# A change to a kernel

A Trainium2 kernel in raw Bass. Each change is traced through the code before it is run; then its result is given, and at the end why.

## The inputs

From the reference program:

~~~python
kernel_name = 'mk_dlrm_tower_d1_rec_r8_0976c5'
~~~

The reference program's inputs, by name, type and shape:

~~~text
dense_ctx: float32 [512, 16]
ids: int32 [512, 27]
tbl_0: float32 [125000, 128]
tbl_1: float32 [1250, 128]
tbl_2: float32 [12500, 128]
tbl_3: float32 [1000, 128]
tbl_4: float32 [1250, 128]
tbl_5: float32 [1250, 128]
tbl_6: float32 [1000, 128]
tbl_7: float32 [1000, 128]
tbl_8: float32 [1000, 128]
tbl_9: float32 [1250, 128]
tbl_10: float32 [1250, 128]
tbl_11: float32 [12500, 128]
tbl_12: float32 [1000, 128]
tbl_13: float32 [1000, 128]
tbl_14: float32 [1250, 128]
tbl_15: float32 [1250, 128]
tbl_16: float32 [12500, 128]
tbl_17: float32 [1000, 128]
tbl_18: float32 [1000, 128]
tbl_19: float32 [12500, 128]
tbl_20: float32 [1250, 128]
tbl_21: float32 [1000, 128]
tbl_22: float32 [1250, 128]
tbl_23: float32 [1250, 128]
tbl_24: float32 [1000, 128]
tbl_25: float32 [1250, 128]
tbl_26: float32 [1000, 128]
W_top1: float32 [367, 512]
b_top1: float32 [512]
W_top2: float32 [512, 256]
b_top2: float32 [256]
W_top3: float32 [256, 1]
~~~

## The kernel

This version passes the check below.

~~~python
import concourse.bass as bass
from concourse import mybir
from contextlib import ExitStack
TABLES = 27
DIM = 128
BATCH = 512
DENSE = 16
H1 = 512
H2 = 256
PAIRS = TABLES * (TABLES - 1) // 2
CHUNKS = 8
ONEHOT = [3, 6, 7, 8, 12, 13, 17, 18, 21, 24]
GATHER = [f for f in range(TABLES) if f not in ONEHOT]
SLOTS = GATHER + ONEHOT
def pair_rows():
    order = []
    for k in range(1, (TABLES - 1) // 2 + 1):
        for i in range(TABLES):
            a, b = sorted((SLOTS[i], SLOTS[(i + k) % TABLES]))
            order.append(b * (b - 1) // 2 + a)
    return order
def dlrm_tower(nc, dense_ctx, ids, onehot_ids, smalls, tables, W1, b1, W2, b2, W3, out):
    fp32 = mybir.dt.float32
    fp32r = mybir.dt.float32r
    i32 = mybir.dt.int32
    ALU = mybir.AluOpType
    ACT = mybir.ActivationFunctionType
    P = 128
    TILES = BATCH // P
    SLOT = 32
    J = P // SLOT
    GRAMS = P // J
    GROUP = 4
    NGATHER, NONE = len(GATHER), len(ONEHOT)
    GROUPS = [list(range(f, min(f + GROUP, NGATHER))) for f in range(0, NGATHER, GROUP)]
    RING = 3
    HOTS = 3
    BY_DVE = 7
    BY_ACT = CHUNKS - BY_DVE
    ROW_TILES = 2
    NG = len(GROUPS)
    PER_BANK = GRAMS // 2
    REACH = (TABLES - 1) // 2
    KC = (PAIRS + DENSE + 1 + P - 1) // P
    KLAST = PAIRS + DENSE + 1 - (KC - 1) * P
    PER_U = GRAMS // (H1 // P)
    U1, U2 = H1 // P, H2 // P
    ctx = ExitStack()
    with ctx:
        def sb(name, shape, dt=fp32):
            return ctx.enter_context(nc.sbuf_tensor(name, shape, dt))
        def ps(name, shape):
            return ctx.enter_context(nc.psum_tensor(name, shape, fp32))
        def sem(name):
            return ctx.enter_context(nc.semaphore(name))
        idx = sb("idx", [P, TILES, TABLES], i32)
        rows = sb("rows", [P, ROW_TILES, NGATHER, DIM])
        spread = sb("spread", [P, RING, BATCH], i32)
        rowI = sb("rowI", [P, CHUNKS], i32)
        row_no = sb("row_no", [P, CHUNKS])
        row_neg = sb("row_neg", [P, CHUNKS])
        small = sb("small", [P, RING, CHUNKS, DIM])
        high = sb("high", [P, 2, CHUNKS, DIM], fp32r)
        low = sb("low", [P, 2, CHUNKS, DIM], fp32r)
        hot_dve = sb("hot_dve", [P, HOTS, BY_DVE, BATCH], fp32r)
        hot_act = sb("hot_act", [P, HOTS, BY_ACT, BATCH], fp32r)
        away = sb("away", [P, BY_ACT, BATCH])
        cols = sb("cols", [P, BATCH, SLOT])
        ident = sb("ident", [P, P])
        ones = sb("ones", [P, P])
        turned = sb("turned", [P, TABLES + REACH, SLOT])
        feat = sb("feat", [P, TILES, KC * P])
        featT = sb("featT", [P, KC, P])
        w1 = sb("w1", [P, KC, H1])
        w2 = sb("w2", [P, U1, H2])
        w3 = sb("w3", [P, U2])
        b2c = sb("b2c", [P, U2])
        h1 = sb("h1", [P, U1, P])
        h2 = sb("h2", [P, U2, P])
        y = sb("y", [1, BATCH])
        psT = [ps(f"psT{i}", [P, GROUP, P]) for i in range(2)]
        psG = [ps(f"psG{i}", [P, 2, 512]) for i in range(2)]
        psA = ps("psA", [P, 512])
        psH = ps("psH", [P, U1, P])
        LAST = TILES - 1
        def gram_ps(t, g):
            o = g % PER_BANK * TABLES
            return psG[t % 2][:, g // PER_BANK, o:o + TABLES]
        psZ = psH[:, 0:KC, :]
        psH2 = psA[:, 0:H2].rearrange("p (c b) -> p c b", c=U2)
        psY = psA[0:1, H2:H2 + P]
        def ps_lookup(i):
            return psG[1][:, i % 2, :]
        ids_in = sem("ids_in")
        dense_in = sem("dense_in")
        w1_in = sem("w1_in")
        w2_in = sem("w2_in")
        spread_in = [sem(f"spread_in{i}") for i in range(RING)]
        small_in = [sem(f"small_in{i}") for i in range(RING)]
        row_ids = sem("row_ids")
        row_nos = sem("row_nos")
        high_made = sem("high_made")
        low_made = sem("low_made")
        hot_made_dve = sem("hot_made_dve")
        hot_made_act = sem("hot_made_act")
        away_made = sem("away_made")
        looked_up = sem("looked_up")
        lookup_kept = sem("lookup_kept")
        gathered = [sem(f"gathered{g}") for g in range(NG)]
        ones_set = sem("ones_set")
        ident_set = sem("ident_set")
        pads_set = sem("pads_set")
        group_turned = sem("group_turned")
        group_kept_dve = sem("group_kept_dve")
        group_kept_act = sem("group_kept_act")
        gram_done = sem("gram_done")
        blocks_turned = sem("blocks_turned")
        pairs_packed = sem("pairs_packed")
        feat_turned = sem("feat_turned")
        feat_kept = sem("feat_kept")
        h1_done = sem("h1_done")
        h1_kept = sem("h1_kept")
        h2_done = sem("h2_done")
        h2_kept = sem("h2_kept")
        y_done = sem("y_done")
        y_kept = sem("y_kept")
        y_out = sem("y_out")
        block = ctx.enter_context(nc.Block())
        def hot(i, c):
            return hot_dve[:, i % HOTS, c, :] if c < BY_DVE else hot_act[:, i % HOTS, c - BY_DVE, :]
        WARM = 17
        AFTER = [[], [0], [1], [2], [], [3], [], [4], [], [5]]
        EARLY = 1
        def by_dve(t, g):
            q = t * NG + g
            return q >= NG + EARLY and (t, g) in ((1, 3), (2, 2), (2, 4), (3, 1), (3, 3))
        def moved(dve, t, g):
            return sum(by_dve(q // NG, q % NG) == dve for q in range(t * NG + g))
        @block.sync
        def _(sp):
            sp.dma_start(idx[:, :, :], ids.rearrange("(t p) f -> p t f", p=P)).then_inc(ids_in, 16)
            def load_small(i):
                sp.dma_start(spread[:, i % RING, :], onehot_ids[i:i + 1, :].partition_broadcast(P)
                             ).then_inc(spread_in[i % RING], 16)
                sp.dma_start(small[:, i % RING, :, :], smalls[:, i, :, :]
                             ).then_inc(small_in[i % RING], 16)
            for i in range(RING):
                load_small(i)
            sp.dma_start(feat[:, :, PAIRS:PAIRS + DENSE],
                         dense_ctx.rearrange("(t p) f -> p t f", p=P)).then_inc(dense_in, 16)
            sp.dma_start(w1[:, 0:KC - 1, :],
                         W1[0:(KC - 1) * P, :].rearrange("(c p) n -> p c n", p=P)).then_inc(w1_in, 16)
            sp.dma_start(w1[0:KLAST - 1, KC - 1, :], W1[(KC - 1) * P:PAIRS + DENSE, :]).then_inc(w1_in, 16)
            sp.dma_start(w1[KLAST - 1:KLAST, KC - 1, :], b1).then_inc(w1_in, 16)
            sp.dma_start(w2[:, :, :], W2.rearrange("(c p) n -> p c n", p=P)).then_inc(w2_in, 16)
            sp.dma_start(w3[:, :], W3).then_inc(w2_in, 16)
            sp.dma_start(b2c[:, :], b2).then_inc(w2_in, 16)
            for i in range(RING, NONE):
                sp.wait_ge(low_made, i - RING + 1)
                sp.wait_ge(hot_made_dve, (i - RING + 1) * BY_DVE)
                sp.wait_ge(hot_made_act, (i - RING + 1) * BY_ACT)
                load_small(i)
            sp.wait_ge(y_kept, TILES)
            sp.dma_start(out, y[0:1, :]).then_inc(y_out, 16)
            sp.wait_ge(y_out, 16)
        @block.gpsimd
        def _(pool):
            nc.gpsimd.memset(ones[:, :], 1.0).then_inc(ones_set, 1)
            pool.wait_ge(ones_set, 1)
            nc.gpsimd.affine_select(out=ident[:, :], in_=ones[:, :], compare_op=ALU.is_equal, fill=0.0,
                                    base=0, pattern=[[-1, P]], channel_multiplier=1).then_inc(ident_set, 1)
            nc.gpsimd.iota(rowI[:, :], pattern=[[1, CHUNKS]], base=0, channel_multiplier=CHUNKS
                           ).then_inc(row_ids, 1)
            pool.wait_ge(ids_in, 16)
            for t in range(TILES):
                for g, group in enumerate(GROUPS):
                    if t > 0:
                        pool.wait_ge(gathered[g], 16 * len(group) * t)
                    if t >= ROW_TILES:
                        pool.wait_ge(group_turned, (t - ROW_TILES) * NG + g + 1)
                    for s in group:
                        f = GATHER[s]
                        pool.indirect_dma_start(rows[:, t % ROW_TILES, s, :], None, tables[f],
                                                bass.IndirectOffsetOnAxis(ap=idx[:, t, f:f + 1], axis=0)
                                                ).then_inc(gathered[g], 16)
        @block.tensor
        def _(pe):
            def turn_group(t, g):
                group = GROUPS[g]
                pe.wait_ge(gathered[g], 16 * len(group) * (t + 1))
                last = max((q for q in range(t * NG + g) if q % NG % 2 == g % 2), default=-1)
                if last >= 0 and by_dve(last // NG, last % NG):
                    pe.wait_ge(group_kept_dve, moved(True, 0, last + 1))
                elif last >= 0:
                    pe.wait_ge(group_kept_act, moved(False, 0, last + 1))
                for i, f in enumerate(group):
                    last = nc.tensor.transpose(psT[g % 2][:, i, :], rows[:, t % ROW_TILES, f, :], ident[:, :])
                last.then_inc(group_turned, 1)
            def lookup(i):
                if i >= 2:
                    pe.wait_ge(lookup_kept, i - 1)
                pe.wait_ge(high_made, i + 1)
                for c in range(CHUNKS):
                    if c < BY_DVE:
                        pe.wait_ge(hot_made_dve, i * BY_DVE + c + 1)
                    else:
                        pe.wait_ge(hot_made_act, i * BY_ACT + c - BY_DVE + 1)
                    nc.tensor.matmul(ps_lookup(i), high[:, i % 2, c, :], hot(i, c), start=(c == 0), stop=False)
                pe.wait_ge(low_made, i + 1)
                for c in range(CHUNKS):
                    last = nc.tensor.matmul(ps_lookup(i), low[:, i % 2, c, :], hot(i, c), start=False,
                                            stop=(c == CHUNKS - 1))
                last.then_inc(looked_up, 1)
            def layer1(t, units):
                if units[0] == 0:
                    pe.wait_ge(feat_kept, t + 1)
                for u in units:
                    for c in range(KC):
                        k = P if c < KC - 1 else KLAST
                        last = nc.tensor.matmul(psH[:, u, :], w1[0:k, c, u * P:(u + 1) * P], featT[0:k, c, :],
                                                start=(c == 0), stop=(c == KC - 1))
                if units[-1] == U1 - 1:
                    last.then_inc(h1_done, 1)
            def gram_products(t):
                if t == 0:
                    pe.wait_ge(lookup_kept, NONE)
                if moved(True, t + 1, 0) > 0:
                    pe.wait_ge(group_kept_dve, moved(True, t + 1, 0))
                pe.wait_ge(group_kept_act, moved(False, t + 1, 0))
                if t >= 2:
                    pe.wait_ge(blocks_turned, t - 1)
                for g in range(GRAMS):
                    if 0 < t < LAST and g % PER_U == PER_U - 1:
                        layer1(t - 1, [g // PER_U])
                    for j in range(J):
                        b = t * P + g * J + j
                        last = nc.tensor.matmul(gram_ps(t, g)[j * SLOT:(j + 1) * SLOT, :],
                                                cols[:, b, 0:SLOT], cols[:, b, 0:TABLES], start=True, stop=True)
                last.then_inc(gram_done, 1)
            def turn_feat(t):
                pe.wait_ge(pairs_packed, t + 1)
                if t > 0:
                    pe.wait_ge(h1_kept, t)
                for c in range(KC):
                    last = nc.tensor.transpose(psZ[:, c, :], feat[:, t, c * P:(c + 1) * P], ident[:, :])
                last.then_inc(feat_turned, 1)
            def layer2(t):
                pe.wait_ge(h1_kept, t + 1)
                if t > 0:
                    pe.wait_ge(y_kept, t)
                for u in range(U2):
                    for c in range(U1):
                        last = nc.tensor.matmul(psH2[:, u, :], w2[:, c, u * P:(u + 1) * P], h1[:, c, :],
                                                start=(c == 0), stop=(c == U1 - 1))
                last.then_inc(h2_done, 1)
            def layer3(t):
                pe.wait_ge(h2_kept, t + 1)
                for c in range(U2):
                    last = nc.tensor.matmul(psY, w3[:, c:c + 1], h2[:, c, :], start=(c == 0), stop=(c == U2 - 1))
                last.then_inc(y_done, 1)
            pe.wait_ge(ident_set, 1)
            for _ in range(WARM):
                nc.tensor.matmul(ps_lookup(1)[:, 0:P], ident[:, :], ones[:, :], start=True, stop=True)
            for i in range(NONE):
                lookup(i)
                for q in AFTER[i]:
                    turn_group(q // NG, q % NG)
            pe.wait_ge(pads_set, 1)
            pe.wait_ge(dense_in, 16)
            pe.wait_ge(w1_in, 48)
            pe.wait_ge(w2_in, 48)
            gram_products(0)
            for g in range(EARLY, NG):
                turn_group(1, g)
            turn_feat(0)
            gram_products(1)
            turn_group(2, 0)
            turn_group(2, 1)
            layer2(0)
            for g in range(2, NG):
                turn_group(2, g)
            turn_feat(1)
            gram_products(2)
            layer3(0)
            turn_group(3, 0)
            turn_group(3, 1)
            turn_feat(2)
            layer2(1)
            turn_group(3, 2)
            layer1(2, range(U1))
            layer3(1)
            for g in range(3, NG):
                turn_group(3, g)
            gram_products(3)
            layer2(2)
            layer3(2)
            turn_feat(3)
            layer1(3, range(U1))
            layer2(3)
            layer3(3)
        def group_cols(t, g):
            group = GROUPS[g]
            return cols[:, t * P:(t + 1) * P, group[0]:group[0] + len(group)]
        def group_ps(g):
            return psT[g % 2][:, 0:len(GROUPS[g]), :].rearrange("p f b -> p b f")
        def blocks(t, m):
            return psG[t % 2][:, :, 0:PER_BANK * TABLES].rearrange(
                "p a (g m) -> p m a g", g=PER_BANK)[:, 0:m, :, :]
        @block.vector
        def _(dve):
            nc.vector.memset(cols[:, :, TABLES:SLOT], 0.0)
            nc.vector.memset(feat[:, :, PAIRS + DENSE:PAIRS + DENSE + 1], 1.0)
            nc.vector.memset(feat[:, :, PAIRS + DENSE + 1:KC * P], 0.0).then_inc(pads_set, 1)
            def keep_group(t, g):
                dve.wait_ge(group_turned, t * NG + g + 1)
                nc.vector.tensor_copy(group_cols(t, g), group_ps(g)).then_inc(group_kept_dve, 1)
            def keep_groups(t, groups):
                for g in groups:
                    if by_dve(t, g):
                        keep_group(t, g)
            def turn_blocks(t):
                dve.wait_ge(gram_done, t + 1)
                if t > 0:
                    dve.wait_ge(pairs_packed, t)
                nc.vector.transpose(turned[:, 0:TABLES, :].rearrange("p m n -> p (m n)"), blocks(t, TABLES))
                nc.vector.transpose(turned[:, TABLES:TABLES + REACH, :].rearrange("p m n -> p (m n)"),
                                    blocks(t, REACH)).then_inc(blocks_turned, 1)
            def keep_feat(t):
                dve.wait_ge(feat_turned, t + 1)
                if t > 0:
                    dve.wait_ge(h1_done, t)
                nc.vector.tensor_copy(featT[:, :, :], psZ).then_inc(feat_kept, 1)
            def keep_y(t):
                dve.wait_ge(y_done, t + 1)
                nc.vector.tensor_copy(y[0:1, t * P:(t + 1) * P], psY).then_inc(y_kept, 1)
            def split_low(i):
                dve.wait_ge(high_made, i + 1)
                if i >= 2:
                    dve.wait_ge(looked_up, i - 1)
                nc.vector.tensor_tensor(low[:, i % 2, :, :], small[:, i % RING, :, :],
                                        high[:, i % 2, :, :].bitcast(fp32), ALU.subtract
                                        ).then_inc(low_made, 1)
            def make_hot(i):
                dve.wait_ge(spread_in[i % RING], 16 * (i // RING + 1))
                if i >= HOTS:
                    dve.wait_ge(looked_up, i - HOTS + 1)
                for c in range(BY_DVE):
                    nc.vector.tensor_scalar(hot_dve[:, i % HOTS, c, :], spread[:, i % RING, :], row_no[:, c:c + 1],
                                            None, ALU.is_equal).then_inc(hot_made_dve, 1)
            dve.wait_ge(row_ids, 1)
            nc.vector.tensor_copy(row_no[:, :], rowI[:, :])
            nc.vector.tensor_scalar(row_neg[:, :], rowI[:, :], -1.0, None, ALU.mult).then_inc(row_nos, 1)
            dve.wait_ge(row_nos, 1)
            make_hot(0)
            split_low(0)
            for i in range(NONE):
                if i + 1 < NONE:
                    make_hot(i + 1)
                    split_low(i + 1)
                for q in AFTER[i]:
                    if by_dve(q // NG, q % NG):
                        keep_group(q // NG, q % NG)
            turn_blocks(0)
            keep_groups(1, range(EARLY, NG))
            keep_feat(0)
            turn_blocks(1)
            keep_groups(2, range(NG))
            keep_feat(1)
            turn_blocks(2)
            keep_y(0)
            keep_groups(3, (0, 1))
            keep_feat(2)
            keep_groups(3, (2,))
            keep_y(1)
            keep_groups(3, range(3, NG))
            turn_blocks(3)
            keep_y(2)
            keep_feat(3)
            keep_y(3)
        @block.scalar
        def _(act):
            def keep_group(t, g):
                act.wait_ge(group_turned, t * NG + g + 1)
                nc.scalar.copy(group_cols(t, g), group_ps(g)).then_inc(group_kept_act, 1)
            def keep_round(t, r):
                if r == 0 and t >= 2:
                    act.wait_ge(blocks_turned, t - 1)
                n = ROUNDS * t + r
                act.wait_ge(gram_done, n + 1)
                for j in (0, 1):
                    last = nc.scalar.copy(gram_dst(t, r, j), gram_block(n, j))
                last.then_inc(gram_kept_act, 1)
            def keep_groups(t, groups):
                for g in groups:
                    if not by_dve(t, g):
                        keep_group(t, g)
            def pack_pairs(t):
                act.wait_ge(blocks_turned, t + 1)
                ring = turned[:, :, :].rearrange("p m n -> p (m n)")
                src = bass.AP(ring.tensor, ring.offset + SLOT, [ring.ap[0], [SLOT, REACH], [SLOT + 1, TABLES]])
                nc.scalar.copy(feat[:, t, 0:PAIRS].rearrange("p (k i) -> p k i", k=REACH), src
                               ).then_inc(pairs_packed, 1)
            def keep_h1(t):
                act.wait_ge(h1_done, t + 1)
                if t > 0:
                    act.wait_ge(h2_done, t)
                nc.scalar.activation(h1[:, :, :], psH[:, :, :], ACT.Relu).then_inc(h1_kept, 1)
            def keep_h2(t):
                act.wait_ge(h2_done, t + 1)
                if t > 0:
                    act.wait_ge(y_done, t)
                for u in range(U2):
                    last = nc.scalar.activation(h2[:, u, :], psH2[:, u, :], ACT.Relu, bias=b2c[:, u:u + 1])
                last.then_inc(h2_kept, 1)
            def split_high(i):
                act.wait_ge(small_in[i % RING], 16 * (i // RING + 1))
                if i >= 2:
                    act.wait_ge(looked_up, i - 1)
                nc.scalar.copy(high[:, i % 2, :, :], small[:, i % RING, :, :]).then_inc(high_made, 1)
            def make_hot(i):
                act.wait_ge(spread_in[i % RING], 16 * (i // RING + 1))
                if i > 0:
                    act.wait_ge(hot_made_act, i * BY_ACT)
                for c in range(BY_ACT):
                    nc.scalar.activation(away[:, c, :], spread[:, i % RING, :], ACT.Abs,
                                         bias=row_neg[:, BY_DVE + c:BY_DVE + c + 1]).then_inc(away_made, 1)
                if i >= HOTS:
                    act.wait_ge(looked_up, i - HOTS + 1)
                for c in range(BY_ACT):
                    act.wait_ge(away_made, i * BY_ACT + c + 1)
                    nc.scalar.activation(hot_act[:, i % HOTS, c, :], away[:, c, :], ACT.Relu, bias=1.0, scale=-1.0
                                         ).then_inc(hot_made_act, 1)
            def keep_lookup(i):
                act.wait_ge(looked_up, i + 1)
                nc.scalar.copy(cols[:, :, NGATHER + i], ps_lookup(i)).then_inc(lookup_kept, 1)
            act.wait_ge(ones_set, 1)
            nc.scalar.activation(h1[0:1, 0, :], ones[0:1, :], ACT.Abs)
            act.wait_ge(row_nos, 1)
            make_hot(0)
            split_high(0)
            for i in range(NONE):
                if i + 1 < NONE:
                    make_hot(i + 1)
                    split_high(i + 1)
                keep_lookup(i)
                for q in AFTER[i]:
                    if not by_dve(q // NG, q % NG):
                        keep_group(q // NG, q % NG)
            keep_groups(1, range(EARLY, 3))
            pack_pairs(0)
            keep_groups(1, range(3, NG))
            pack_pairs(1)
            keep_h1(0)
            keep_groups(2, (0, 1))
            act.wait_ge(w2_in, 48)
            keep_h2(0)
            keep_groups(2, range(2, NG))
            pack_pairs(2)
            keep_h1(1)
            keep_groups(3, (0, 1))
            keep_h2(1)
            keep_groups(3, (2,))
            keep_h1(2)
            keep_groups(3, range(3, NG))
            pack_pairs(3)
            keep_h2(2)
            keep_h1(3)
            keep_h2(3)
def kernel(**inputs):
    import numpy as np
    import concourse.bacc as bacc
    from concourse.bass_utils import run_bass_kernel_spmd
    nc = bacc.Bacc("TRN2", target_bir_lowering=False, num_devices=1)
    arrays = {}
    def given(name, a):
        arrays[name] = np.ascontiguousarray(a)
        return nc.dram_tensor(name, arrays[name].shape, mybir.dt.from_np(arrays[name].dtype),
                              kind="ExternalInput").ap()
    w = np.asarray(inputs["W_top1"])
    w = np.concatenate([w[np.array(pair_rows())], w[PAIRS:]], axis=0)
    ids = np.asarray(inputs["ids"]).reshape(-1, 4, 32, TABLES).transpose(0, 2, 1, 3).reshape(BATCH, TABLES)
    smalls = np.zeros((len(ONEHOT), 128 * CHUNKS, DIM), np.float32)
    for i, f in enumerate(ONEHOT):
        smalls[i, :len(inputs[f"tbl_{f}"])] = inputs[f"tbl_{f}"]
    smalls = smalls.reshape(len(ONEHOT), 128, CHUNKS, DIM).transpose(1, 0, 2, 3)
    args = [given("dense_dram", inputs["dense_ctx"]), given("ids_dram", ids),
            given("onehot_ids_dram", ids[:, ONEHOT].T),
            given("smalls_dram", smalls),
            [given(f"table{f}_dram", inputs[f"tbl_{f}"]) if f in GATHER else None for f in range(TABLES)],
            given("w1_dram", w), given("b1_dram", np.asarray(inputs["b_top1"]).reshape(1, H1)),
            given("w2_dram", inputs["W_top2"]),
            given("b2_dram", np.asarray(inputs["b_top2"]).reshape(H2 // 128, 128).T),
            given("w3_dram", np.asarray(inputs["W_top3"]).reshape(H2 // 128, 128).T)]
    out = nc.dram_tensor("y_dram", (1, BATCH), mybir.dt.float32, kind="ExternalOutput").ap()
    dlrm_tower(nc, *args, out)
    r = run_bass_kernel_spmd(nc, [arrays], core_ids=[0])
    return r.results[0]["y_dram"].reshape(BATCH, 1)
~~~

## The check

Each version is built for the chip and then run in the instruction-level simulator with its race detector on. The run must end, and the outputs must be finite and agree with the reference within bounds. A version can fail by a data race, a semaphore race, a deadlock, NaN or inf, wrong values, a read of memory that it has not written, or a refusal by the build. The simulator fills memory that was never written with NaN and refuses most reads of bytes that still belong to an earlier tile.

## Change 1, to the kernel above

~~~diff
--- before.py
+++ after.py
@@ -9,7 +9,7 @@
 H2 = 256
 PAIRS = TABLES * (TABLES - 1) // 2
 CHUNKS = 8
-ONEHOT = [3, 6, 7, 8, 12, 13, 17, 18, 21, 24]
+ONEHOT = [3, 6, 7, 8, 12, 13, 17, 18, 21]
 GATHER = [f for f in range(TABLES) if f not in ONEHOT]
 SLOTS = GATHER + ONEHOT
 def pair_rows():
@@ -86,8 +86,12 @@
         def gram_ps(t, g):
             o = g % PER_BANK * TABLES
             return psG[t % 2][:, g // PER_BANK, o:o + TABLES]
-        psZ = psH[:, 0:KC, :]
-        psH2 = psA[:, 0:H2].rearrange("p (c b) -> p c b", c=U2)
+        def feat_ps(t, c):
+            return psH[:, c, :] if t < LAST or c == 0 else psG[LAST % 2][:, c - 1, 0:P]
+        def h1_ps(t, u):
+            return psH[:, u, :] if t < LAST else psT[u][:, 0, :] if u < 2 else psG[1 - LAST % 2][:, u - 2, 0:P]
+        def h2_ps(t, u):
+            return psA[:, u * P:(u + 1) * P] if t < LAST or u == 0 else psH[:, 1, :]
         psY = psA[0:1, H2:H2 + P]
         def ps_lookup(i):
             return psG[1][:, i % 2, :]
@@ -129,7 +133,7 @@
         def hot(i, c):
             return hot_dve[:, i % HOTS, c, :] if c < BY_DVE else hot_act[:, i % HOTS, c - BY_DVE, :]
         WARM = 17
-        AFTER = [[], [0], [1], [2], [], [3], [], [4], [], [5]]
+        AFTER = [[], [0], [1], [2], [], [3], [4], [], [5]]
         EARLY = 1
         def by_dve(t, g):
             q = t * NG + g
@@ -212,14 +216,13 @@
                                             stop=(c == CHUNKS - 1))
                 last.then_inc(looked_up, 1)
             def layer1(t, units):
-                if units[0] == 0:
-                    pe.wait_ge(feat_kept, t + 1)
                 for u in units:
                     for c in range(KC):
+                        if u == 0:
+                            pe.wait_ge(feat_kept, KC * (t + 1) if t < LAST else KC * t + c + 1)
                         k = P if c < KC - 1 else KLAST
-                        last = nc.tensor.matmul(psH[:, u, :], w1[0:k, c, u * P:(u + 1) * P], featT[0:k, c, :],
+                        last = nc.tensor.matmul(h1_ps(t, u), w1[0:k, c, u * P:(u + 1) * P], featT[0:k, c, :],
                                                 start=(c == 0), stop=(c == KC - 1))
-                if units[-1] == U1 - 1:
                     last.then_inc(h1_done, 1)
             def gram_products(t):
                 if t == 0:
@@ -240,22 +243,23 @@
             def turn_feat(t):
                 pe.wait_ge(pairs_packed, t + 1)
                 if t > 0:
-                    pe.wait_ge(h1_kept, t)
+                    pe.wait_ge(h1_kept, U1 * t)
                 for c in range(KC):
-                    last = nc.tensor.transpose(psZ[:, c, :], feat[:, t, c * P:(c + 1) * P], ident[:, :])
-                last.then_inc(feat_turned, 1)
+                    nc.tensor.transpose(feat_ps(t, c), feat[:, t, c * P:(c + 1) * P], ident[:, :]
+                                        ).then_inc(feat_turned, 1)
             def layer2(t):
-                pe.wait_ge(h1_kept, t + 1)
                 if t > 0:
                     pe.wait_ge(y_kept, t)
                 for u in range(U2):
                     for c in range(U1):
-                        last = nc.tensor.matmul(psH2[:, u, :], w2[:, c, u * P:(u + 1) * P], h1[:, c, :],
+                        if u == 0:
+                            pe.wait_ge(h1_kept, U1 * t + c + 1)
+                        last = nc.tensor.matmul(h2_ps(t, u), w2[:, c, u * P:(u + 1) * P], h1[:, c, :],
                                                 start=(c == 0), stop=(c == U1 - 1))
-                last.then_inc(h2_done, 1)
+                    last.then_inc(h2_done, 1)
             def layer3(t):
-                pe.wait_ge(h2_kept, t + 1)
                 for c in range(U2):
+                    pe.wait_ge(h2_kept, U2 * t + c + 1)
                     last = nc.tensor.matmul(psY, w3[:, c:c + 1], h2[:, c, :], start=(c == 0), stop=(c == U2 - 1))
                 last.then_inc(y_done, 1)
             pe.wait_ge(ident_set, 1)
@@ -279,22 +283,22 @@
             layer2(0)
             for g in range(2, NG):
                 turn_group(2, g)
+            layer3(0)
             turn_feat(1)
             gram_products(2)
-            layer3(0)
             turn_group(3, 0)
             turn_group(3, 1)
-            turn_feat(2)
             layer2(1)
             turn_group(3, 2)
+            turn_feat(2)
             layer1(2, range(U1))
             layer3(1)
             for g in range(3, NG):
                 turn_group(3, g)
             gram_products(3)
             layer2(2)
+            turn_feat(3)
             layer3(2)
-            turn_feat(3)
             layer1(3, range(U1))
             layer2(3)
             layer3(3)
@@ -326,10 +330,15 @@
                 nc.vector.transpose(turned[:, TABLES:TABLES + REACH, :].rearrange("p m n -> p (m n)"),
                                     blocks(t, REACH)).then_inc(blocks_turned, 1)
             def keep_feat(t):
-                dve.wait_ge(feat_turned, t + 1)
                 if t > 0:
-                    dve.wait_ge(h1_done, t)
-                nc.vector.tensor_copy(featT[:, :, :], psZ).then_inc(feat_kept, 1)
+                    dve.wait_ge(h1_done, U1 * t)
+                if t < LAST:
+                    dve.wait_ge(feat_turned, KC * (t + 1))
+                    nc.vector.tensor_copy(featT[:, :, :], psH[:, 0:KC, :]).then_inc(feat_kept, KC)
+                else:
+                    for c in range(KC):
+                        dve.wait_ge(feat_turned, KC * t + c + 1)
+                        nc.vector.tensor_copy(featT[:, c, :], feat_ps(t, c)).then_inc(feat_kept, 1)
             def keep_y(t):
                 dve.wait_ge(y_done, t + 1)
                 nc.vector.tensor_copy(y[0:1, t * P:(t + 1) * P], psY).then_inc(y_kept, 1)
@@ -365,17 +374,17 @@
             keep_feat(0)
             turn_blocks(1)
             keep_groups(2, range(NG))
+            keep_y(0)
             keep_feat(1)
             turn_blocks(2)
-            keep_y(0)
             keep_groups(3, (0, 1))
+            keep_groups(3, (2,))
             keep_feat(2)
-            keep_groups(3, (2,))
             keep_y(1)
             keep_groups(3, range(3, NG))
             turn_blocks(3)
+            keep_feat(3)
             keep_y(2)
-            keep_feat(3)
             keep_y(3)
         @block.scalar
         def _(act):
@@ -401,17 +410,22 @@
                 nc.scalar.copy(feat[:, t, 0:PAIRS].rearrange("p (k i) -> p k i", k=REACH), src
                                ).then_inc(pairs_packed, 1)
             def keep_h1(t):
-                act.wait_ge(h1_done, t + 1)
                 if t > 0:
-                    act.wait_ge(h2_done, t)
-                nc.scalar.activation(h1[:, :, :], psH[:, :, :], ACT.Relu).then_inc(h1_kept, 1)
+                    act.wait_ge(h2_done, U2 * t)
+                if t < LAST:
+                    act.wait_ge(h1_done, U1 * (t + 1))
+                    nc.scalar.activation(h1[:, :, :], psH[:, :, :], ACT.Relu).then_inc(h1_kept, U1)
+                else:
+                    for u in range(U1):
+                        act.wait_ge(h1_done, U1 * t + u + 1)
+                        nc.scalar.activation(h1[:, u, :], h1_ps(t, u), ACT.Relu).then_inc(h1_kept, 1)
             def keep_h2(t):
-                act.wait_ge(h2_done, t + 1)
                 if t > 0:
                     act.wait_ge(y_done, t)
                 for u in range(U2):
-                    last = nc.scalar.activation(h2[:, u, :], psH2[:, u, :], ACT.Relu, bias=b2c[:, u:u + 1])
-                last.then_inc(h2_kept, 1)
+                    act.wait_ge(h2_done, U2 * t + (u + 1 if t == LAST else U2))
+                    nc.scalar.activation(h2[:, u, :], h2_ps(t, u), ACT.Relu, bias=b2c[:, u:u + 1]
+                                         ).then_inc(h2_kept, 1)
             def split_high(i):
                 act.wait_ge(small_in[i % RING], 16 * (i // RING + 1))
                 if i >= 2:
@@ -449,15 +463,15 @@
             keep_groups(1, range(EARLY, 3))
             pack_pairs(0)
             keep_groups(1, range(3, NG))
-            pack_pairs(1)
             keep_h1(0)
             keep_groups(2, (0, 1))
+            pack_pairs(1)
             act.wait_ge(w2_in, 48)
             keep_h2(0)
             keep_groups(2, range(2, NG))
-            pack_pairs(2)
             keep_h1(1)
             keep_groups(3, (0, 1))
+            pack_pairs(2)
             keep_h2(1)
             keep_groups(3, (2,))
             keep_h1(2)
~~~

### Trace

1. Hunks in order.
 - ONEHOT loses 24, so NONE=9 and NGATHER=18.
 - `psZ` and `psH2` become `feat_ps`, `h1_ps` and `h2_ps`, which on tile 3 use psG, psT and psH.
 - AFTER has nine entries.
 - `layer1` increments `h1_done` per unit and waits on `feat_kept` in units of KC=3.
 - `turn_feat` increments `feat_turned` per chunk.
 - `layer2` waits on `h1_kept` per chunk and increments `h2_done` per unit.
 - `layer3` waits on `h2_kept` per chunk.
 - PE, DVE and ACT orders move `layer3(0)`, `turn_feat(2)`, `turn_feat(3)`, `keep_y`, `keep_feat` and `pack_pairs`.
 - `keep_feat`, `keep_h1` and `keep_h2` follow the finer counts.

2. Table split. 18 gathered features give groups of 4,4,4,4,2, so NG stays 5. `AFTER` names q 0 to 5 once each over nine lookups, and `EARLY = 1` starts tile 1 at group 1. `cols` slots 18 to 26 come from `NGATHER + i`. `given(...) if f in GATHER` supplies table 24. `pair_rows` derives from SLOTS, so W1 follows. `rows` grows by 1024 bytes; all SBUF tensors sum to about 199,700 bytes per partition against about 212,992 usable. Space holds.

3. Counts. `feat_kept` gets 3 per tile (one increment of 3, or three of 1). `layer1` waits for 3, 6, 9, then 10, 11, 12. `h1_done` gets 4 per tile, and `keep_feat` waits for 4, 8, 12. `h1_kept` gets 4 per tile; `turn_feat(3)` waits for 12. `h2_done` and `h2_kept` get 2 per tile. Each semaphore has one incrementing engine, so no wait is met by rival increments. Increments of `KC` and `U1` on compute instructions are above 1. The Trainium skill's overview lists compute semaphores as incrementing by 1, but shows no refusal of a larger value; a small doubt remains.

4. Is there a cycle in the new orders?
 - ACT runs `keep_h1(0)`, group keeps (2,0) and (2,1), `pack_pairs(1)`, `keep_h2(0)`. PE reaches these after `gram_products(1)`, which needs `feat_kept` 3 from `keep_feat(0)`. `turn_blocks(1)` needs only `gram_done` 2 and `pairs_packed` 1. Open.
 - PE `layer3(0)` needs `h2_kept` from `keep_h2(0)`, whose `h2_done` 2 comes from the earlier `layer2(0)`. DVE `keep_y(0)` stands after (2,2) and (2,4) and before `keep_feat(1)`, as PE does.
 - `keep_h1(1)` needs `layer1(1)` inside `gram_products(2)`; `feat_kept` 6 needs `pairs_packed` 2, already issued. `pack_pairs(2)` needs `turn_blocks(2)`, which DVE puts before `keep_groups(3, (0, 1))`.
 - PE (3,2) needs (3,0) kept, which precedes `pack_pairs(2)`. `turn_feat(2)`, `keep_feat(2)`, `layer1(2)`, `layer3(1)`, `keep_y(1)` line up.
 - At the end, DVE runs `keep_feat(3)` then `keep_y(2)`; PE runs `turn_feat(3)` then `layer3(2)`. `layer2(3)` waits for `y_kept` 3, which `keep_y(2)` gives.
 No deadlock is seen.

5. Tile 3 `feat_ps`: chunk 0 in psH, chunks 1 and 2 in the two banks of psG[1]. Is gram 3 still being read there? `pairs_packed` 4 follows `blocks_turned` 4, after both DVE transposes. psH was read by `keep_h1(2)`, covered by `h1_kept` 12. The three chunks lie in three banks, so DVE copying chunk 0 does not meet PE writing chunk 1.

6. Tile 3 `h1_ps`: psT[0], psT[1], psG[0] bank 0 and bank 1. `gram_products(3)` waited for every group keep, freeing psT. psG[0] was last read by `turn_blocks(2)`, older than `blocks_turned` 4. One bank per unit, so ACT reading unit 0 is apart from PE on unit 1.

7. Tile 3 `h2_ps`: unit 0 in psA, unit 1 in psH. DVE's read of psH chunk 0 preceded `feat_kept` 10, which `layer1(3)` awaited. `layer3(3)` writes `psY`, also in psA, after `h2_kept` 7, meaning unit 0 has been read; unit 1 is in psH. Safe on this tile.

8. Does the same `layer3` wait serve tiles 0 to 2? There `h2_ps(t, 1)` is `psA[:, 128:256]`, and `psY = psA[0:1, H2:H2 + P]` is columns 256 to 383 of the same 2 KiB bank. `keep_h2` issues unit 0 and unit 1 back to back, each with `.then_inc(h2_kept, 1)`. `layer3` at c=0 does `pe.wait_ge(h2_kept, U2 * t + c + 1)`: 1, 3, 5 for t=0, 1, 2. That value is reached when unit 0's activation finishes; unit 1's may still be reading partitions 0 to 127 of psA. PE then writes psY with `start=True` in partition 0 of that bank, quadrant 0. The removed `pe.wait_ge(h2_kept, t + 1)` had covered both units.

9. Does another wait order them? For t=0, the PE waits between on kept groups are for (2,0) and (2,1) by ACT, both before `keep_h2(0)`, and (2,2) by DVE. For t=1, (3,0), `pairs_packed` 3, `h1_kept` 8 and `feat_kept` 9 all precede `keep_h2(1)` or do not depend on it. For t=2, `pairs_packed` 4 is issued on ACT just before `keep_h2(2)`; after it PE has three transposes and then `layer3(2)`. None follows unit 1's activation. The wait for `U2 * t + 2` comes only at c=1, after c=0 was issued.

10. Are disjoint columns enough? The Trainium skill's PSUM page says no: a TensorE write and a ScalarE read on one bank and quadrant collide even at disjoint columns, and the hardware does not arbitrate. So this is an unordered pair in the bank sense, on three tiles. On t=2 the window is narrow but real: PE and ACT are released by the same packing, and unit 1's activation runs about when the transposes end. Values in the simulator would probably stay right, because the bytes differ.

11. Remaining reuse. `h2` is rewritten only after `y_done` t; `featT` after `h1_done` 4t; `h1` after `h2_done` 2t. `y_kept` t guards psY against `layer2(t)`. These hold.

12. Weighing. The only fault followed to its end is step 8: ACT's read of psA unit 1 against PE's first psY matmul for t=0 to 2, ordered by nothing. A bank conflict is counted as a data race. The doubts are whether the detector works by bank or by bytes, and whether it needs an overlap in time. The forecast is a data race.

Verdict before the run: it fails with a data race (chance of passing: 30 in 100).

### Result

The version failed with a data race.

~~~text
PsumBankConflict: PSUM bank conflict (core 0): PE WRITE(psA) and the earlier Activation READ(psA) both use PSUM bank 6, partitions 0-31, and nothing orders them: the earlier instruction is Activation instruction #53 and engine PE is only synchronized with Activation instructions through #52.
Prior Instruction I-1680 : ACT Activation wait:S[h2_done]>=2 out=[dt.float32@h2_set+128:[[256, 128], [1, 128]]] in=[dt.float32@psA_set+128:[[512, 128], [1, 128]], dt.float32@b2c_set+1:[[2, 128], [1, 1]], 1, 0] func=ActivationFunctionType.Relu  update:S[h2_kept]++1
Current Instruction I-986 :  PE Matmult wait:S[h2_kept]>=1 out=[dt.float32@psA_set+256:[[512, 1], [1, 128]]] in=[dt.float32@h2_set:[[256, 128], [1, 128]], dt.float32@w3_set:[[2, 128], [1, 1]]] start_tensor_calc=True stop_tensor_calc=False tile_size=(128, 32) tile_position=(0, 0) 
~~~

## Trying a fix

Step 8 found it. `S[h2_kept]>=1` is `layer3(0)` at c=0; Activation #53 reads `psA` from column 128, unit 1, and PE is synchronized only through #52. Tiles 0 to 2 need both units counted before `psY` is written; tile 3 does not.

~~~diff
--- before.py
+++ after.py
@@ -260,5 +260,5 @@
             def layer3(t):
                 for c in range(U2):
-                    pe.wait_ge(h2_kept, U2 * t + c + 1)
+                    pe.wait_ge(h2_kept, U2 * t + (c + 1 if t == LAST else U2))
                     last = nc.tensor.matmul(psY, w3[:, c:c + 1], h2[:, c, :], start=(c == 0), stop=(c == U2 - 1))
                 last.then_inc(y_done, 1)
~~~

The waits become 2, 4, 6 on tiles 0 to 2, so unit 1's read ends before `psY` is written. Tile 3 keeps 7 and 8, with unit 1 in `psH`. `keep_h2` issues both increments without needing `layer3` of its own tile, so no cycle arises. The remaining risk is a second conflict hidden behind this one, in tile 3's reuse of `psG`, `psT` and `psH`; the waits traced in steps 5 to 7 cover those banks. Chance of passing: 90 in 100.

The patched version passed the check.

The run confirms that no further fault trips the check; it does not test tile 3's finer waits alone, and the patched version was not run on a chip. The patch cures the fault by ordering unit 1's read before the write of `psY`. It gives up the overlap of `layer3`'s first matmul with that read on tiles 0 to 2. For those tiles, `keep_h2` could instead give one increment of `U2` on its last activation.

## Why change 1 failed

The rule is in the message and on the Trainium skill's PSUM page: accesses of two engines to one bank and 32-partition quadrant need an order, even at disjoint columns. In the earlier passing kernel a single increment on the last activation and `pe.wait_ge(h2_kept, t + 1)` covered both units.

A chip is at risk too: that page measures ScalarE reads against TensorE writes as raising `PSUM_COLLISION`, mostly with wrong read data, when the two overlap. Whether they overlap here was not run.

The trace in hindsight. The forecast of a data race was right. Steps 8 and 9 and the bank rule of step 10 decided it, and they hold. Step 10's timing on tile 2, "about when the transposes end", is a guess and was not run; the message shows tile 0 only. Step 12's doubt is settled: the check goes by bank and partitions, and a missing order suffices. Step 3's doubt about increments above 1 is settled for this check: the patched version keeps the increments of `KC` and `U1` and passed.

To carry over. When a wait for a whole stage is split into per-chunk counts, check at each lowered count that every access by another engine to the same bank and 32-partition quadrant is still ordered against the access behind the wait, including chunks at other columns of that bank, separately for each tile whose buffers differ.
